# A change to a kernel

A Trainium2 kernel in Tile for eight cores. Each change is traced through the code before it is run; then its result is given, and at the end why.

## The inputs

From the reference program:

~~~python
kernel_name = 'mk_flamingo_gated_d1_seqx_r8_923132'
~~~

The reference program's inputs, by name, type and shape, before any split over the cores:

~~~text
x: bfloat16 [32, 64, 512]
ctx_4096: bfloat16 [32, 64, 512]
mask_1x1xSxS2_ff0: bfloat16 [1, 1, 64, 64]
g_xattn: bfloat16 [1]
g_ffn: bfloat16 [1]
L0_xattn_Wq: bfloat16 [4096, 512]
L0_xattn_Wk: bfloat16 [1024, 512]
L0_xattn_Wv: bfloat16 [1024, 512]
L0_xattn_Wo: bfloat16 [512, 4096]
L0_xattn_q_norm_w: bfloat16 [128]
L0_xattn_k_norm_w: bfloat16 [128]
L0_ffn_gate_w: bfloat16 [16, 512]
L0_ffn_w_gate_up: bfloat16 [16, 256, 512]
L0_ffn_w_down: bfloat16 [16, 512, 128]
L0_ffn_shared_w_gate_up: bfloat16 [1024, 512]
L0_ffn_shared_w_down: bfloat16 [512, 512]
~~~

## The kernel

This version passes the check below.

~~~python
from concourse import mybir
from concourse.masks import make_identity
import concourse.bass as bass
from concourse.libnrt import ArmIdentity
from concourse.kernels.custom_comms.operand import get_peer_info
BF = mybir.dt.bfloat16
F32 = mybir.dt.float32
FH = mybir.dt.float16
ALU = mybir.AluOpType
ACT = mybir.ActivationFunctionType
AX = mybir.AxisListType
PSUM = bass.MemoryType.PSUM
def input_shard_spec():
    C = ("core_a", "core_b", "hbm")
    return {
        "x": (C, None, None),
        "ctx_4096": (C, None, None),
        "L0_xattn_Wq": (C, None),
        "L0_xattn_Wv": (C, None),
        "L0_xattn_Wo": (None, C),
        "L0_ffn_w_gate_up": (C, None, None),
        "L0_ffn_w_down": (C, None, None),
        "L0_ffn_shared_w_gate_up": (C, None),
        "L0_ffn_shared_w_down": (C, None),
    }
def kernel(tc, ins, outs):
    nc = tc.nc
    out = outs[0]
    x, ctx = ins["x"], ins["ctx_4096"]
    Wq, Wk, Wv, Wo = (ins["L0_xattn_" + n] for n in ("Wq", "Wk", "Wv", "Wo"))
    GU, DN = ins["L0_ffn_w_gate_up"], ins["L0_ffn_w_down"]
    SGU, SD, GW = ins["L0_ffn_shared_w_gate_up"], ins["L0_ffn_shared_w_down"], ins["L0_ffn_gate_w"]
    mask = ins["mask_1x1xSxS2_ff0"]
    groups = [list(range(8))]
    NG = 8
    with (
        tc.sbuf_pool(name="per", bufs=1) as per,
        tc.sbuf_pool(name="wk", bufs=2) as wk,
        tc.tile_pool(name="psA", bufs=2, space=PSUM) as psA,
        tc.tile_pool(name="psB", bufs=1, space=PSUM) as psB,
    ):
        early_cm = tc.sbuf_pool(name="early", bufs=1)
        early = early_cm.__enter__()
        ctx_n = early.tile([128, 2, 512], BF, name="ctx_n")
        x_n = per.tile([128, 2, 512], BF, name="x_n")
        wq_n = early.tile([128, 4, 512], BF, name="wq_n")
        wk_n = early.tile([128, 4, 512], BF, name="wk_n")
        wks_n = early.tile([64, 512], BF, name="wks_n")
        wv_n = early.tile([128, 512], BF, name="wv_n")
        wo_n = early.tile([128, 4, 512], BF, name="wo_n")
        gu_n = early.tile([128, 4, 512], BF, name="gu_n")
        dn_n = early.tile([128, 2, 4, 128], BF, name="dn_n")
        sgu_n = early.tile([128, 512], BF, name="sgu_n")
        sd_n = early.tile([64, 512], BF, name="sd_n")
        gw_n = early.tile([16, 512], BF, name="gw_n")
        maskt = per.tile([128, 64], BF, name="maskt")
        nw = per.tile([128, 2], BF, name="nw")
        gts = per.tile([128, 2], BF, name="gts")
        ctx_r = ctx[:, :, :].rearrange("(t b) s d -> (b s) t d", b=2)
        x_r = x[:, :, :].rearrange("(t b) s d -> (b s) t d", b=2)
        wk_r = Wk[:, :].rearrange("(a p) f -> p a f", p=128)
        wq_r = Wq[:, :].rearrange("(a p) f -> p a f", p=128)
        pid = nc.scalar.partition_id()
        nc.scalar.dma_start(out=wks_n[:], in_=Wk[bass.ds(pid * 64 + 512, 64), :])
        nc.sync.dma_start(out=ctx_n[:], in_=ctx_r)
        nc.sync.dma_start(out=wk_n[:, 0:2, :], in_=wk_r[:, 0:2, :])
        nc.sync.dma_start(out=wv_n[:], in_=Wv[:, :])
        nc.sync.dma_start(out=wk_n[:, 2:4, :], in_=wk_r[:, 2:4, :])
        nc.sync.dma_start(out=wq_n[:, 0:2, :], in_=wq_r[:, 0:2, :])
        nc.sync.dma_start(out=x_n[:], in_=x_r)
        ET = mybir.EngineType
        order_cm = tc.manual_schedule(engines={ET.PE, ET.Activation, ET.DVE, ET.Pool})
        order_cm.__enter__()
        ident = per.tile([128, 128], BF, name="ident")
        make_identity(nc, ident[:])
        ones1 = per.tile([128, 1], BF, name="ones1")
        nc.vector.memset(ones1[:], 1.0)
        zer = early.tile([128, 512], BF, name="zer")
        nc.vector.memset(zer[:], 0.0)
        mhalf = per.tile([128, 8], F32, name="mhalf")
        nc.vector.memset(mhalf[:], -0.5)
        identh = per.tile([128, 128], FH, name="identh")
        nc.vector.tensor_copy(out=identh[:], in_=ident[:])
        iota = per.tile([128, 16], F32, name="iota")
        nc.gpsimd.iota(iota[:], [[1, 16]], base=0, channel_multiplier=0, allow_small_or_imprecise_dtypes=True)
        ptz = [per.tile([128, 2, 4, 128], FH, name=f"ptz{i}") for i in range(2)]
        rot = [0]
        inatt = []
        def big(shape, dt, name):
            if inatt:
                rot[0] = (rot[0] + 1) % 4 if inatt[0] else 2 + (rot[0] + 1) % 2
                if rot[0] < 2:
                    return psB.tile(shape, dt, name=name, tag=f"acc{rot[0]}")
                return psB.tile(shape, dt, name=name, tag="op", bufs=2)
            rot[0] = (rot[0] + 1) % 6
            if rot[0] < 2:
                return psA.tile(shape, dt, name=name, tag="big")
            if rot[0] < 4:
                return psB.tile(shape, dt, name=name, tag="op", bufs=2)
            return psB.tile(shape, dt, name=name, tag=("sp", "pt")[rot[0] - 4])
        def evac(out_ap, in_ap, eng):
            if eng == "v":
                return nc.vector.tensor_copy(out=out_ap, in_=in_ap)
            return nc.scalar.copy(out=out_ap, in_=in_ap)
        def tr4(dst, src, eng, dt=BF, rows=128):
            ps = big([128, 4, rows], dt, "ps_tr")
            for kb in range(4):
                nc.tensor.transpose(ps[:, kb, :], src[:, kb * 128:(kb + 1) * 128], (ident if dt == BF else identh)[0:rows, 0:rows])
            return evac(dst, ps[:], eng)
        def tr8(T, col, srcs, eng, dt=BF, tag=None):
            ps = psB.tile([128, 2, 4, 128], dt, name="ps_tr", tag=tag) if tag else big([128, 2, 4, 128], dt, "ps_tr")
            for a in range(2):
                for kb in range(4):
                    nc.tensor.transpose(ps[:, a, kb, :], srcs[a][:, kb * 128:(kb + 1) * 128], (ident if dt == BF else identh)[:])
            return evac(T[:, :, col:col + 256].rearrange("p k (a f) -> p a k f", f=128), ps[:], eng)
        wq_t = [early.tile([128, 4, 256], BF, name=f"wq_t{h}") for h in range(2)]
        wo_t = [early.tile([128, 2, 512], BF, name=f"wo_t{h}") for h in range(2)]
        wv_t = early.tile([128, 4, 128], BF, name="wv_t")
        gu_t = per.tile([128, 4, 512], BF, name="gu_t")
        m_t = per.tile([128, 1792], BF, name="m_t")
        wq_all = [per.tile([128, 8, 4, 256], BF, name=f"wq_all{h}") for h in range(2)]
        wo_all = [per.tile([128, 8, 2, 512], BF, name=f"wo_all{h}") for h in range(2)]
        wkT = early.tile([128, 4, 512], BF, name="wkT")
        wkT1 = early.tile([128, 8, 4, 64], BF, name="wkT1")
        wks_t = early.tile([128, 4, 64], BF, name="wks_t")
        wvT = early.tile([128, 8, 4, 128], BF, name="wvT")
        ctxT = early.tile([128, 4, 256], BF, name="ctxT")
        xT = per.tile([128, 4, 256], FH, name="xT")
        gT = per.tile([128, 4, 16], BF, name="gT")
        def gather(cc, dst, src, sem):
            return cc.remote_dma_broadcast_einops(dst, src, remote_sem=sem, repeat="R p f -> S p R f")
        def prep_wq(h):
            for a in range(2):
                g = tr4(wq_t[h][:, :, a * 128:(a + 1) * 128], wq_n[:, 2 * h + a, :], "vs"[a])
            return g
        def prep_wo(h, engs="vs"):
            for j in range(2):
                ps = big([128, 4, 128], BF, "ps_wo")
                for a in range(4):
                    nc.tensor.transpose(ps[:, a, :], wo_n[:, a, (2 * h + j) * 128:(2 * h + j + 1) * 128], ident[:])
                g = evac(wo_t[h][:, j, :], ps[:].rearrange("p a f -> p (a f)"), engs[j])
            return g
        def after(load, dep):
            tc.add_manual_dep(load.ins, dep.ins.name, mybir.DependencyInfo(mybir.DependencyClass.Sync, mybir.DependencyReason.DATA), reason="dma queue order")
        cc_cm = tc.collective(replica_groups=groups, shared_outs=[wq_all[0][:], wq_all[1][:], wo_all[0][:], wo_all[1][:], wvT[:], wkT1[:]], sems=6)
        cc = cc_cm.__enter__()
        def send(i, dst, src):
            inc = gather(cc, dst, src, cc.sems[i])
            cc.wait_inc(cc.sems[i], inc, acquire=[dst])
        def send_wq(h):
            send((0, 2)[h], wq_all[h][:].rearrange("p r k f -> p r (k f)"), wq_t[h][:].rearrange("p k f -> p (k f)"))
        def send_wo(h):
            send(3 + h, wo_all[h][:].rearrange("p r h f -> p r (h f)"), wo_t[h][:].rearrange("p h f -> p (h f)"))
        def warm(n):
            junk = psB.tile([128, 512], F32, name="junk", tag="sp")
            for _ in range(n):
                nc.tensor.matmul(junk[:], zer[:, 0:128], zer[:], start=True, stop=True)
        def ln_stats(src):
            st = wk.tile([128, 6], F32, name="st")
            mv = wk.tile([128, 2], F32, name="mv")
            rs = wk.tile([128, 1], F32, name="rs")
            nc.vector.bn_stats(out=st[:], in_=src)
            nc.vector.bn_aggr(out=mv[:], in_=st[:])
            nc.vector.tensor_scalar(out=rs[:], in0=mv[:, 1:2], scalar1=1e-5, scalar2=None, op0=ALU.add)
            nc.gpsimd.tensor_tensor(out=rs[:], in0=rs[:], in1=mhalf[:, 0:1], op=ALU.pow)
            return mv, rs
        def ln_apply(src, dst, mvrs):
            mv, rs = mvrs
            return nc.vector.tensor_scalar(out=dst, in0=src, scalar1=mv[:, 0:1], scalar2=rs[:], op0=ALU.subtract, op1=ALU.mult)
        def ln_lo(src, hi_part, mvrs, lo):
            mv, rs = mvrs
            f = wk.tile([128, 512], F32, name="lnf")
            nc.vector.tensor_scalar(out=f[:], in0=src, scalar1=mv[:, 0:1], scalar2=rs[:], op0=ALU.subtract, op1=ALU.mult)
            nc.gpsimd.tensor_tensor(out=lo, in0=f[:], in1=hi_part, op=ALU.subtract)
        xh = per.tile([128, 2, 512], FH, name="xh")
        wqk = per.tile([128, 1], F32, name="wqk")
        kT = per.tile([128, 8, 256], FH, name="kT")
        v_sb = per.tile([128, 2, 1024], FH, name="v_sb")
        kh = early.tile([128, 2, 1024], FH, name="kh")
        ksq = early.tile([128, 512], F32, name="ksq")
        kss = early.tile([128, 2, 8], F32, name="kss")
        kps = {}
        def k_mm(half, t):
            kp = psB.tile([128, 512], F32, name="kp", tag="op" if half else f"acc{t}", bufs=2 if half else None)
            for kb in range(4):
                w, o = (wkT1[:, :, kb, :], kp[:].rearrange("p (r f) -> p r f", r=8)) if half else (wkT[:, kb, :], kp[:])
                nc.tensor.matmul(o, ctxT[:, kb, t * 128:(t + 1) * 128], w, start=kb == 0, stop=kb == 3)
            kps[half, t] = kp
        def k_sq2(half):
            for t in range(2):
                for g in range(4):
                    nc.scalar.activation(out=ksq[:, g * 128:(g + 1) * 128], in_=kps[half, t][:, g * 128:(g + 1) * 128], func=ACT.Square, accum_out=kss[:, t, half * 4 + g:half * 4 + g + 1])
            ks = kss[:, :, half * 4:half * 4 + 4]
            nc.vector.tensor_scalar(out=ks, in0=ks, scalar1=1.0 / 128, scalar2=1e-5, op0=ALU.mult, op1=ALU.add)
            nc.gpsimd.tensor_tensor(out=ks, in0=ks, in1=mhalf[:].rearrange("p (t g) -> p t g", t=2), op=ALU.pow)
        def k_sq(half, t):
            kp = kps[half, t]
            for g in range(4):
                nc.scalar.activation(out=ksq[:, g * 128:(g + 1) * 128], in_=kp[:, g * 128:(g + 1) * 128], func=ACT.Square, accum_out=kss[:, t, half * 4 + g:half * 4 + g + 1])
            gs = slice(half * 4, half * 4 + 4)
            nc.vector.tensor_scalar(out=kss[:, t, gs], in0=kss[:, t, gs], scalar1=1.0 / 128, scalar2=1e-5, op0=ALU.mult, op1=ALU.add)
            nc.gpsimd.tensor_tensor(out=kss[:, t, gs], in0=kss[:, t, gs], in1=mhalf[:, 0:4], op=ALU.pow)
        def k_norm(half, t):
            hs = slice(half * 512, half * 512 + 512)
            gs = slice(half * 4, half * 4 + 4)
            return nc.vector.tensor_tensor(
                out=kh[:, t, hs].rearrange("p (g f) -> p g f", f=128),
                in0=kps[half, t][:].rearrange("p (g f) -> p g f", f=128),
                in1=kss[:, t, gs].unsqueeze(2).broadcast_to([128, 4, 128]), op=ALU.mult)
        def k_tr(half, t, name="ps_k"):
            gs = slice(half * 4, half * 4 + 4)
            ps = psB.tile([128, 4, 128], FH, name=name, tag="op" if half else f"acc{t}", bufs=2 if half else None)
            for g in range(4):
                nc.tensor.transpose(ps[:, g, :], kh[:, t, (half * 4 + g) * 128:(half * 4 + g + 1) * 128], identh[:])
            nc.vector.tensor_scalar(out=kT[:, gs, t * 128:(t + 1) * 128], in0=ps[:], scalar1=wqk[:], scalar2=None, op0=ALU.mult)
        def ffn_gu(a, eng):
            tr8(gu_t, a * 256, [gu_n[:, 2 * a, :], gu_n[:, 2 * a + 1, :]], eng)
        def ffn_dn(eng):
            ps = big([128, 8, 128], BF, "ps_dn")
            for e in range(2):
                for a in range(4):
                    nc.tensor.transpose(ps[:, e * 4 + a, :], dn_n[:, e, a, :], ident[:])
            evac(m_t[:, 768:1792].rearrange("p (a f) -> p a f", a=8), ps[:], eng)
        def v_proj(half, t, eng):
            hs = slice(half * 512, half * 512 + 512)
            vp = psB.tile([128, 512], F32, name="vp", tag=("sp", "pt")[t]) if half else psA.tile([128, 512], F32, name="vp", tag="big")
            for kb in range(4):
                nc.tensor.matmul(vp[:].rearrange("p (r f) -> p r f", r=4), ctxT[:, kb, t * 128:(t + 1) * 128], wvT[:, half * 4:half * 4 + 4, kb, :], start=kb == 0, stop=kb == 3)
            evac(v_sb[:, t, hs], vp[:], eng)
        warm(5)
        tr8(ctxT, 0, [ctx_n[:, 0, :], ctx_n[:, 1, :]], "v")
        def wk_tr(a, eng):
            tr4(wkT[:, :, a * 128:(a + 1) * 128], wk_n[:, a, :], eng)
        wk_tr(0, "s")
        wk_tr(1, "v")
        gate0 = tr4(wks_t[:], wks_n[:], "v", rows=64)
        send(5, wkT1[:].rearrange("p r k f -> p r (k f)"), wks_t[:].rearrange("p k f -> p (k f)"))
        with nc.allow_non_contiguous_dma(reason="tiny"):
            for c, n in enumerate(("q", "k")):
                after(nc.sync.dma_start(out=nw[:, c:c + 1], in_=ins[f"L0_xattn_{n}_norm_w"][:].unsqueeze(1)), gate0)
        tr4(wv_t[:], wv_n[:], "s")
        send(1, wvT[:].rearrange("p r k f -> p r (k f)"), wv_t[:].rearrange("p k f -> p (k f)"))
        wk_tr(2, "v")
        wk_tr(3, "s")
        prep_wq(0)
        send_wq(0)
        mvrs = [ln_stats(x_n[:, t, :]) for t in range(2)]
        for t in range(2):
            gate = ln_apply(x_n[:, t, :], xh[:, t, :], mvrs[t])
        for i in range(2):
            nc.gpsimd.memset(ptz[i][:], 0.0)
        mask2 = mask[:, :, :, :].rearrange("a b q k -> (a b q) k")
        with nc.allow_non_contiguous_dma(reason="tiny"):
            for d in (
                nc.sync.dma_start(out=wq_n[:, 2:4, :], in_=wq_r[:, 2:4, :]),
                nc.sync.dma_start(out=wo_n[:], in_=Wo[:, :].rearrange("(a p) f -> p a f", p=128)),
                nc.sync.dma_start(out=maskt[0:64, :], in_=mask2),
                nc.sync.dma_start(out=maskt[64:128, :], in_=mask2),
                nc.sync.dma_start(out=gts[:, 0:1], in_=ins["g_xattn"][:].unsqueeze(0).broadcast_to([128, 1])),
                nc.sync.dma_start(out=gts[:, 1:2], in_=ins["g_ffn"][:].unsqueeze(0).broadcast_to([128, 1])),
                nc.sync.dma_start(out=gu_n[:], in_=GU[:, :, :].rearrange("e (a p) f -> p (e a) f", p=128)),
            ):
                after(d, gate)
        k_mm(0, 0)
        k_mm(0, 1)
        k_sq2(0)
        nc.vector.tensor_tensor(out=wqk[:], in0=nw[:, 0:1], in1=nw[:, 1:2], op=ALU.mult)
        k_mm(1, 0)
        k_mm(1, 1)
        tr8(xT, 0, [xh[:, 0, :], xh[:, 1, :]], "v", dt=FH)
        k_sq2(1)
        v_proj(0, 0, "s")
        k_norm(0, 0)
        k_norm(0, 1)
        v_proj(0, 1, "v")
        v_proj(1, 0, "s")
        k_norm(1, 0)
        k_norm(1, 1)
        k_tr(0, 0)
        k_tr(0, 1)
        v_proj(1, 1, "s")
        k_tr(1, 0)
        k_tr(1, 1)
        oT = per.tile([128, 32, 256], FH, name="oT")
        acc = {}
        st_ = [dict() for _ in range(NG)]
        def hi(i):
            return i // 4, 2 * (i % 4)
        def q_mm(i, hp):
            half, s0 = hi(i)
            qp = psA.tile([128, 2, 256], F32, name="qp", tag="big")
            for j in range(2):
                for kb in range(4):
                    nc.tensor.matmul(qp[:, j, :], wq_all[half][:, s0 + hp, kb, j * 128:(j + 1) * 128], xT[:, kb, :], start=kb == 0, stop=kb == 3)
            st_[i]["qp", hp] = qp
        def q_ev(i, hp):
            d = st_[i]
            if hp == 0:
                d["q"] = wk.tile([128, 4, 4, 64], FH, name="q_sb")
                d["q2"] = wk.tile([128, 4, 4, 64], BF, name="q2")
            qv = d["qp", hp][:].rearrange("p j (b s) -> p j b s", s=64)
            qo = d["q"][:, :, hp * 2:hp * 2 + 2, :].rearrange("p b j s -> p j b s")
            return (nc.vector.tensor_copy if hp else nc.scalar.copy)(out=qo, in_=qv)
        def q_sq(i, hp):
            d = st_[i]
            nc.scalar.activation(out=d["q2"][:, :, hp * 2:hp * 2 + 2, :], in_=d["q"][:, :, hp * 2:hp * 2 + 2, :], func=ACT.Square)
        def s_mm(i):
            d = st_[i]
            _, s0 = hi(i)
            d["ssq"] = ssq = psB.tile([128, 8], F32, name="ssq", tag="acc1" if i > 2 else "pt")
            d["sp"] = sp = psB.tile([128, 8, 64], F32, name="sp", tag="sp")
            for hp in range(2):
                for b in range(4):
                    n = hp * 4 + b
                    nc.tensor.matmul(ssq[:, n:n + 1], d["q2"][:, b, hp * 2:hp * 2 + 2, :].rearrange("p j s -> p (j s)"), ones1[:], start=True, stop=True)
            for hp in range(2):
                for b in range(4):
                    n = hp * 4 + b
                    nc.tensor.matmul(sp[:, n, :], d["q"][:, b, hp * 2:hp * 2 + 2, :].rearrange("p j s -> p (j s)"), kT[:, s0 + hp, b * 64:(b + 1) * 64], start=True, stop=True)
        def bsl(t):
            return slice(0, 4) if t is None else slice(2 * t, 2 * t + 2)
        def hb(ap):
            return ap.rearrange("p (h b) -> p h b", b=4)
        def hbk(ap):
            return ap.rearrange("p (h b) k -> p h b k", b=4)
        def c_tiles(i):
            d = st_[i]
            if "rq" not in d:
                d["rq"] = wk.tile([128, 8], F32, name="rq")
                d["t1"] = wk.tile([128, 8, 64], F32, name="t1")
                d["nm"] = wk.tile([128, 8], F32, name="nm")
                d["ex"] = wk.tile([128, 8, 64], FH, name="ex")
                d["sm"] = wk.tile([128, 8], F32, name="sm")
                d["pr"] = wk.tile([128, 8, 64], FH, name="pr")
            return d
        def c_rq(i, t=None):
            d = c_tiles(i)
            rq, bs = hb(d["rq"][:])[:, :, bsl(t)], bsl(t)
            nc.vector.tensor_scalar(out=rq, in0=hb(d["ssq"][:])[:, :, bs], scalar1=128e-5, scalar2=None, op0=ALU.add)
            nc.gpsimd.tensor_tensor(out=rq, in0=rq, in1=hb(mhalf[:])[:, :, bs], op=ALU.pow)
        def bc(ap, t):
            return hb(ap)[:, :, bsl(t)].unsqueeze(3).broadcast_to([128, 2, 4 if t is None else 2, 64])
        def c_t1(i, t=None, eng=None):
            d = c_tiles(i)
            t1 = hbk(d["t1"][:])[:, :, bsl(t)]
            nc.vector.tensor_tensor(out=t1, in0=hbk(d["sp"][:])[:, :, bsl(t)], in1=bc(d["rq"][:], t), op=ALU.mult)
            (eng or nc.gpsimd).tensor_tensor(out=t1, in0=t1, in1=maskt[:].unsqueeze(1).unsqueeze(1).broadcast_to([128, 2, 4 if t is None else 2, 64]), op=ALU.add)
        def c_max(i, t=None):
            d = c_tiles(i)
            nc.vector.tensor_reduce(out=hb(d["nm"][:])[:, :, bsl(t)], in_=hbk(d["t1"][:])[:, :, bsl(t)], axis=AX.X, op=ALU.max)
        def c_sub(i, t=None, eng=None):
            d = c_tiles(i)
            t1 = hbk(d["t1"][:])[:, :, bsl(t)]
            (eng or nc.gpsimd).tensor_tensor(out=t1, in0=t1, in1=bc(d["nm"][:], t), op=ALU.subtract)
        def c_exp(i, t=None):
            d = c_tiles(i)
            nc.scalar.activation(out=hbk(d["ex"][:])[:, :, bsl(t)], in_=hbk(d["t1"][:])[:, :, bsl(t)], func=ACT.Exp)
        def c_sum(i, t=None):
            d = c_tiles(i)
            sm = hb(d["sm"][:])[:, :, bsl(t)]
            nc.vector.tensor_reduce(out=sm, in_=hbk(d["ex"][:])[:, :, bsl(t)], axis=AX.X, op=ALU.add)
        def c_rcp(i):
            sm = st_[i]["sm"]
            nc.vector.reciprocal(out=sm[:], in_=sm[:])
        def c_prm(i, t=None):
            d = c_tiles(i)
            nc.vector.tensor_tensor(out=hbk(d["pr"][:])[:, :, bsl(t)], in0=hbk(d["ex"][:])[:, :, bsl(t)], in1=bc(d["sm"][:], t), op=ALU.mult)
        def pt_mm(i, t=None):
            d = st_[i]
            tl = range(2) if t is None else [t]
            pt = psB.tile([128, 2, 2, 128], FH, name="pt", tag="pt")
            for tt in tl:
                for hp in range(2):
                    nc.tensor.transpose(pt[:, tt, hp, :], hbk(d["pr"][:])[:, hp, 2 * tt:2 * tt + 2, :].rearrange("p b k -> p (b k)"), identh[:])
            d["pt"] = pt
        def z_ev(i):
            pt, z = st_[i]["pt"], ptz[i % 2]
            for half in range(2):
                pp = slice(half * 64, half * 64 + 64)
                nc.scalar.copy(out=z[pp, :, :, pp], in_=pt[pp].rearrange("p t hp (j s) -> p t (hp j) s", s=64))
        def pv_mm(i, tl=(0, 1)):
            _, s0 = hi(i)
            z = ptz[i % 2]
            for t in tl:
                op_ = psB.tile([128, 4, 128], F32, name="op_", tag="op", bufs=2)
                for hp in range(2):
                    nc.tensor.matmul(op_[:, 2 * hp:2 * hp + 2, :], v_sb[:, t, (s0 + hp) * 128:(s0 + hp + 1) * 128], z[:, t, 2 * hp:2 * hp + 2, :], start=True, stop=True)
                st_[i]["op", t] = op_
        def o_ev(i, tl=(0, 1), eng="s"):
            for t in tl:
                evac(oT[:, i * 4:i * 4 + 4, t * 128:(t + 1) * 128], st_[i]["op", t][:], eng)
        def o_mm(t, i, j0=0, j1=4):
            half, s0 = hi(i)
            if t not in acc:
                acc[t] = psB.tile([128, 512], F32, name=f"at{t}", tag=f"acc{t}")
            for j in range(j0, j1):
                hd = i * 4 + j
                nc.tensor.matmul(acc[t][:], oT[:, hd, t * 128:(t + 1) * 128], wo_all[half][:, s0 + j // 2, j % 2, :], start=hd == 0, stop=hd == 31)
        late_ = {}
        def open_ffn():
            cc_cm.__exit__(None, None, None)
            early_cm.__exit__(None, None, None)
            late_["cm"] = tc.tile_pool(name="late", bufs=1, reuse_waits="tile")
            late_["p"] = late_["cm"].__enter__()
            late_["gu"] = gu_all = late_["p"].tile([128, 8, 4, 512], BF, name="gu_all")
            late_["m"] = m_all = late_["p"].tile([128, 8, 1792], BF, name="m_all")
            with tc.collective(replica_groups=groups, shared_outs=[gu_all[:], m_all[:]], sems=2, stream="ffn") as c2:
                inc2 = gather(c2, gu_all[:].rearrange("p r k f -> p r (k f)"), gu_t[:].rearrange("p k f -> p (k f)"), c2.sems[0])
                inc3 = gather(c2, m_all[:], m_t[:], c2.sems[1])
                c2.wait_inc(c2.sems[0], inc2, acquire=[gu_all[:]])
                c2.wait_inc(c2.sems[1], inc3, acquire=[m_all[:]])
        inatt.append(0)
        rot[0] = 0
        tg = per.tile([128, 2], F32, name="tg")
        q_mm(0, 0)
        q_ev(0, 0)
        q_mm(0, 1)
        q_ev(0, 1)
        q_sq(0, 0)
        inatt[0] = 1
        gate2 = prep_wq(1)
        send_wq(1)
        with nc.allow_non_contiguous_dma(reason="tiny"):
            for d in (
                nc.sync.dma_start(out=dn_n[:], in_=DN[:, :, :].rearrange("e (a p) f -> p e a f", p=128)),
                nc.sync.dma_start(out=sgu_n[:], in_=SGU[:, :]),
                nc.sync.dma_start(out=sd_n[:], in_=SD[:, :]),
                nc.sync.dma_start(out=gw_n[:], in_=GW[:, :]),
            ):
                after(d, gate2)
        q_sq(0, 1)
        q_mm(1, 0)
        q_ev(1, 0)
        s_mm(0)
        c_rq(0)
        q_mm(1, 1)
        q_ev(1, 1)
        q_sq(1, 0)
        c_t1(0, eng=nc.vector)
        q_sq(1, 1)
        q_mm(2, 0)
        q_ev(2, 0)
        prep_wo(0, "ss")
        s_mm(1)
        c_rq(1)
        c_max(0)
        c_sub(0, eng=nc.vector)
        send_wo(0)
        q_sq(2, 0)
        q_mm(2, 1)
        q_ev(2, 1)
        c_exp(0)
        q_sq(2, 1)
        c_t1(1, eng=nc.vector)
        prep_wo(1, "ss")
        send_wo(1)
        q_mm(3, 0)
        s_mm(2)
        c_rq(2)
        c_sum(0)
        c_rcp(0)
        c_prm(0)
        q_ev(3, 0)
        ffn_gu(0, "s")
        for i in range(3, NG):
            j1, j2, j3 = i - 1, i - 2, i - 3
            c_max(j2)
            c_sub(j2)
            if i > 4:
                c_sum(j3)
                c_rcp(j3)
                c_prm(j3)
            if i == 3:
                c_t1(j1)
                q_sq(i, 0)
                ffn_gu(1, "s")
                q_mm(i, 1)
                q_ev(i, 1)
                pt_mm(j3)
                c_exp(j2)
                q_sq(i, 1)
                z_ev(j3)
                ffn_dn("v")
                tr4(m_t[:, 0:512].rearrange("p (k f) -> p k f", k=4), sgu_n[:], "v")
                tr4(m_t[:, 512:768].rearrange("p (k f) -> p k f", k=4), sd_n[:], "v", rows=64)
                tr4(gT[:], gw_n[:], "v", rows=16)
                c_sum(1)
                c_rcp(1)
                c_prm(1)
                q_mm(4, 0)
                q_ev(4, 0)
            else:
                if i > 4:
                    q_mm(i, 0)
                    q_ev(i, 0)
                else:
                    q_mm(i, 1)
                pv_mm(i - 4)
                o_ev(i - 4)
                q_sq(i, 0)
                if i > 4:
                    q_mm(i, 1)
                q_ev(i, 1)
                c_t1(j1, eng=nc.vector)
                pt_mm(j3)
                q_sq(i, 1)
                z_ev(j3)
                c_exp(j2)
                o_mm(0, i - 4)
            s_mm(i)
            c_rq(i)
            if i == 5:
                nc.scalar.activation(out=tg[:], in_=gts[:], func=ACT.Tanh)
                open_ffn()
        late, late_cm, gu_all, m_all = late_["p"], late_["cm"], late_["gu"], late_["m"]
        at = acc
        inatt[0] = 0
        x1 = late.tile([128, 2, 512], F32, name="x1")
        x2h = xh
        x2T = xT
        x2l = late.tile([128, 2, 512], FH, name="x2l")
        x2lT = late.tile([128, 4, 256], FH, name="x2lT")
        cT = late.tile([16, 256], FH, name="cT")
        def ln2_a(t):
            nc.vector.scalar_tensor_tensor(out=x1[:, t, :], in0=at[t][:], scalar=tg[:, 0:1], in1=x_n[:, t, :], op0=ALU.mult, op1=ALU.add)
            return ln_stats(x1[:, t, :])
        def x2_tr(t, src, dst, engs="vs"):
            for h in range(2):
                ps = big([128, 2, 128], FH, "ps_x2")
                for k in range(2):
                    kb = 2 * h + k
                    nc.tensor.transpose(ps[:, k, :], src[:, t, kb * 128:(kb + 1) * 128], identh[:])
                evac(dst[:, 2 * h:2 * h + 2, t * 128:(t + 1) * 128], ps[:], engs[h])
        c_max(6)
        c_sub(6)
        c_sum(5)
        c_rcp(5)
        c_prm(5)
        c_t1(7, eng=nc.vector)
        c_max(7)
        c_sub(7)
        o_mm(1, 0)
        pv_mm(4)
        o_ev(4)
        o_mm(1, 1)
        pt_mm(5)
        c_exp(6)
        z_ev(5)
        c_sum(6)
        c_rcp(6)
        c_prm(6)
        o_mm(1, 2)
        pv_mm(5)
        o_ev(5)
        c_exp(7)
        c_sum(7)
        c_rcp(7)
        c_prm(7)
        o_mm(0, 4)
        pt_mm(6)
        z_ev(6)
        o_mm(1, 3)
        pv_mm(6)
        o_ev(6, eng="v")
        pt_mm(7)
        z_ev(7)
        o_mm(0, 5)
        pv_mm(7)
        o_ev(7, (0,))
        silu_warm = wk.tile([128, 1], F32, name="silu_warm")
        nc.scalar.activation(out=silu_warm[:], in_=mhalf[:, 0:1], func=ACT.Silu)
        o_ev(7, (1,), eng="v")
        o_mm(0, 6)
        o_mm(0, 7)
        mr0 = ln2_a(0)
        ln_apply(x1[:, 0, :], x2h[:, 0, :], mr0)
        for i in range(4, 7):
            o_mm(1, i)
        x2_tr(0, x2h, x2T)
        o_mm(1, 7)
        inatt.clear()
        def router_a(t):
            lp = psB.tile([128, 16], F32, name="lp", tag=f"acc{t}")
            for part in range(2):
                for kb in range(4):
                    nc.tensor.matmul(lp[:], (x2T, x2lT)[part][:, kb, t * 128:(t + 1) * 128], gT[:, kb, :], start=part + kb == 0, stop=part + kb == 4)
            lg = wk.tile([128, 16], F32, name="lg")
            nc.vector.tensor_copy(out=lg[:], in_=lp[:])
            mx = wk.tile([128, 8], F32, name="mx")
            ix = wk.tile([128, 8], mybir.dt.uint32, name="ix")
            ixf = wk.tile([128, 2], F32, name="ixf")
            nc.vector.max(out=mx[:], in_=lg[:])
            dd = wk.tile([128, 1], F32, name="dd")
            nc.vector.tensor_tensor(out=dd[:], in0=mx[:, 0:1], in1=mx[:, 1:2], op=ALU.subtract)
            nc.scalar.activation(out=dd[:], in_=dd[:], func=ACT.Tanh, scale=0.5)
            nc.vector.max_index(out=ix[:], in_max=mx[:], in_values=lg[:])
            nc.vector.tensor_copy(out=ixf[:], in_=ix[:, 0:2])
            w12 = wk.tile([128, 2], F32, name="w12")
            nc.gpsimd.tensor_scalar(out=w12[:, 0:1], in0=dd[:], scalar1=0.5, scalar2=0.5, op0=ALU.mult, op1=ALU.add)
            nc.gpsimd.tensor_scalar(out=w12[:, 1:2], in0=dd[:], scalar1=-0.5, scalar2=0.5, op0=ALU.mult, op1=ALU.add)
            c1 = wk.tile([128, 16], F32, name="c1")
            c2 = wk.tile([128, 16], F32, name="c2")
            cb = wk.tile([128, 16], FH, name="cb")
            nc.gpsimd.tensor_scalar(out=c1[:], in0=iota[:], scalar1=ixf[:, 0:1], scalar2=w12[:, 0:1], op0=ALU.is_equal, op1=ALU.mult)
            nc.gpsimd.tensor_scalar(out=c2[:], in0=iota[:], scalar1=ixf[:, 1:2], scalar2=w12[:, 1:2], op0=ALU.is_equal, op1=ALU.mult)
            nc.gpsimd.tensor_tensor(out=cb[:], in0=c1[:], in1=c2[:], op=ALU.add)
            return cb
        c_dram = [nc.dram_tensor(f"c_dram{t}", [16, 128], FH) for t in range(2)]
        c_all = wo_all[0][:].rearrange("p r h f -> p (r h f)")[:, 0:4096].bitcast(FH).rearrange("p (u e t) -> p u e t", u=2, e=16)
        def router_b(t, cb):
            ts = slice(t * 128, (t + 1) * 128)
            cp = big([16, 128], FH, "cp")
            nc.tensor.transpose(cp[:], cb[:], identh[:])
            nc.vector.tensor_copy(out=cT[:, ts], in_=cp[:])
            nc.sync.dma_start(out=c_dram[t][:, :], in_=cT[:, ts])
            nc.sync.dma_start(out=c_all[:, t], in_=c_dram[t][:, :].unsqueeze(0).broadcast_to([128, 16, 128]))
        wq_flat = [w[:].rearrange("p r k f -> p (r k f)") for w in wq_all]
        acts = wq_flat[1][:, 0:5120].rearrange("p (i t) -> p i t", t=256)
        tms, cbps = {}, {}
        def up(i, t=None):
            ts = slice(0, 256) if t is None else slice(t * 128, t * 128 + 128)
            n = ts.stop - ts.start
            gp = big([128, 2, n], F32, "gp")
            for j in range(2):
                for kb in range(4):
                    if i < 4:
                        w = m_all[:, j * 4 + i, kb * 128:(kb + 1) * 128]
                    else:
                        r, el = (i - 4) // 2, (i - 4) % 2
                        o = el * 256 + j * 128
                        w = gu_all[:, r, kb, o:o + 128]
                    nc.tensor.matmul(gp[:, j, :], w, x2T[:, kb, ts], start=kb == 0, stop=kb == 3)
            sg = wk.tile([128, 256], BF, name="sg", bufs=3)
            nc.scalar.activation(out=sg[:, ts], in_=gp[:, 0, :], func=ACT.Silu)
            nc.vector.tensor_tensor(out=acts[:, i, ts], in0=gp[:, 1, :], in1=sg[:, ts], op=ALU.mult)
        def combine(t, i0, i1):
            ts = slice(t * 128, (t + 1) * 128)
            nc.vector.tensor_tensor(out=acts[:, i0:i1, ts], in0=acts[:, i0:i1, ts], in1=c_all[:, t, i0 - 4:i1 - 4, :], op=ALU.mult)
        mr1 = ln2_a(1)
        up(0, 0)
        up(1, 0)
        up(2, 0)
        ln_apply(x1[:, 1, :], x2h[:, 1, :], mr1)
        for i in range(3, 6):
            up(i, 0)
        x2_tr(1, x2h, x2T, "ss")
        up(6, 0)
        ln_lo(x1[:, 0, :], x2h[:, 0, :], mr0, x2l[:, 0, :])
        up(7, 0)
        up(0, 1)
        up(1, 1)
        up(2, 1)
        up(3, 1)
        x2_tr(0, x2l, x2lT)
        ln_lo(x1[:, 1, :], x2h[:, 1, :], mr1, x2l[:, 1, :])
        up(4, 1)
        cb0 = router_a(0)
        up(5, 1)
        up(6, 1)
        up(7, 1)
        up(8)
        x2_tr(1, x2l, x2lT)
        up(9)
        router_b(0, cb0)
        cb1 = router_a(1)
        up(10)
        up(11)
        up(12)
        router_b(1, cb1)
        for i in range(13, 20):
            up(i)
            if i == 17:
                combine(0, 4, 16)
        combine(0, 16, 20)
        y_bf = wq_flat[1][:, 5120:6144].rearrange("p (t f) -> p t f", t=2)
        pieces = [(0, 0, 256), (0, 256, 256), (1, 0, 256), (1, 256, 256)]
        y_all, o = [], 0
        for _, _, cn in pieces:
            y_all.append(wq_flat[0][:, o:o + 8 * cn].rearrange("p (r f) -> p r f", r=8))
            o += 8 * cn
        out_r = out[:, :, :].rearrange("(r t b) s d -> t (b s) r d", t=2, b=2)
        def down(ps, t, c0, cn):
            for i in range(20):
                if i < 4:
                    r0, rn = c0 // 64, cn // 64
                    w = m_all[:, r0:r0 + rn, 512 + i * 64:512 + (i + 1) * 64]
                    o = ps.rearrange("p (r f) -> p r f", r=rn)
                else:
                    r, el = (i - 4) // 2, (i - 4) % 2
                    w = m_all[:, r, 768 + el * 512 + c0:768 + el * 512 + c0 + cn]
                    o = ps
                nc.tensor.matmul(o, acts[:, i, t * 128:(t + 1) * 128], w, start=i == 0, stop=i == 19)
        at_logical = {a.logical: a.pa for a in (ArmIdentity(k, n=128) for k in range(128))}
        def ship(cc, n, t, c0, cn):
            src = y_bf[:, t, c0:c0 + cn]
            for arm in tc.SwitchCoreId([ET.Pool, ET.SP], n=128):
                rank = arm.logical % 8
                base = arm.logical - rank
                root = at_logical[base]
                if rank:
                    peer = get_peer_info(arm.pa, root)
                    cc.remote_dma(y_all[n][:, rank, :], src, remote_sem=cc.sems[n], pid=root.pnc, routing_id=root.rid, dma_engine_mask=peer.peer_dma_mask)
                else:
                    if n == 0:
                        cc.wait_entry_barrier(synchronizes=[y_all[n]])
                    total = sum(get_peer_info(at_logical[base + r], root).peer_dma_mask.bit_count() for r in range(1, 8))
                    nc.sync.dma_start(out=out_r[t][:, 0, c0:c0 + cn], in_=src)
                    cc.wait_inc(cc.sems[n], total, acquire=[y_all[n]])
                    nc.sync.dma_start(out=out_r[t][:, 1:8, c0:c0 + cn], in_=y_all[n][:, 1:8, :])
        def finish_y(ps, t, c0, cn):
            nc.vector.scalar_tensor_tensor(out=y_bf[:, t, c0:c0 + cn], in0=ps, scalar=tg[:, 1:2], in1=x1[:, t, c0:c0 + cn], op0=ALU.mult, op1=ALU.add)
        with tc.collective(replica_groups=groups, shared_outs=y_all, sems=4, stream="out") as cc:
            for n, (t, c0, cn) in enumerate(pieces):
                yp = psB.tile([128, cn], F32, name="yp", tag=f"acc{n % 2}")
                down(yp[:], t, c0, cn)
                if n == 0:
                    combine(1, 4, 20)
                finish_y(yp[:], t, c0, cn)
                ship(cc, n, t, c0, cn)
        order_cm.__exit__(None, None, None)
        late_cm.__exit__(None, None, None)
~~~

## The check

Each version is built for the chip and then run in the instruction-level simulator with its race detector on. The run must end, and the outputs must be finite and agree with the reference within bounds. A version can fail by a data race, a semaphore race, a deadlock, NaN or inf, wrong values, a read of memory that it has not written, or a refusal by the build. The simulator fills memory that was never written with NaN and refuses most reads of bytes that still belong to an earlier tile. Tile gives a tile its slot at its first write; tiles of one tag take their slots in the order in which the code first writes them, while other ready work may be reordered; a deadlock over slots is found when the kernel is built. The race detector takes semaphore waits and drains, with what follows from them, as order. Queue order serves between TensorE's matmuls and transposes, except in the row-tile case below; on another engine it does not order a compute instruction's write after an earlier compute instruction's read, whatever the distance. It also counts as data races, when nothing orders them, two engines on one PSUM bank and 32-partition quadrant, reads included; two matmuls from different row tiles of one tiling mode into one bank and quadrant; and two Pool instructions in which different Q7 cores both read or both write the same 16 partitions, the cores being counted from each operand's start partition. A wait on an engine's compute instruction covers its earlier compute instructions. Most reads of SBUF or PSUM bytes last written under another tensor's name are refused, padding included.

## Change 1, to the kernel above

~~~diff
--- before.py
+++ after.py
@@ -83,7 +83,7 @@
         nc.vector.tensor_copy(out=identh[:], in_=ident[:])
         iota = per.tile([128, 16], F32, name="iota")
         nc.gpsimd.iota(iota[:], [[1, 16]], base=0, channel_multiplier=0, allow_small_or_imprecise_dtypes=True)
-        ptz = [per.tile([128, 2, 4, 128], FH, name=f"ptz{i}") for i in range(2)]
+        ptz = [per.tile([128, 4, 128], FH, name=f"ptz{i}") for i in range(2)]
         rot = [0]
         inatt = []
         def big(shape, dt, name):
@@ -247,8 +247,6 @@
         mvrs = [ln_stats(x_n[:, t, :]) for t in range(2)]
         for t in range(2):
             gate = ln_apply(x_n[:, t, :], xh[:, t, :], mvrs[t])
-        for i in range(2):
-            nc.gpsimd.memset(ptz[i][:], 0.0)
         mask2 = mask[:, :, :, :].rearrange("a b q k -> (a b q) k")
         with nc.allow_non_contiguous_dma(reason="tiny"):
             for d in (
@@ -375,16 +373,16 @@
             d["pt"] = pt
         def z_ev(i):
             pt, z = st_[i]["pt"], ptz[i % 2]
-            for half in range(2):
-                pp = slice(half * 64, half * 64 + 64)
-                nc.scalar.copy(out=z[pp, :, :, pp], in_=pt[pp].rearrange("p t hp (j s) -> p t (hp j) s", s=64))
+            nc.scalar.copy(out=z[:], in_=pt[:].rearrange("p t hp f -> p (t hp) f"))
         def pv_mm(i, tl=(0, 1)):
             _, s0 = hi(i)
             z = ptz[i % 2]
             for t in tl:
                 op_ = psB.tile([128, 4, 128], F32, name="op_", tag="op", bufs=2)
                 for hp in range(2):
-                    nc.tensor.matmul(op_[:, 2 * hp:2 * hp + 2, :], v_sb[:, t, (s0 + hp) * 128:(s0 + hp + 1) * 128], z[:, t, 2 * hp:2 * hp + 2, :], start=True, stop=True)
+                    for b in range(2):
+                        pp = slice(b * 64, b * 64 + 64)
+                        nc.tensor.matmul(op_[:, 2 * hp:2 * hp + 2, pp], v_sb[pp, t, (s0 + hp) * 128:(s0 + hp + 1) * 128], z[pp, 2 * t + hp, :].rearrange("p (j s) -> p j s", s=64), start=True, stop=True)
                 st_[i]["op", t] = op_
         def o_ev(i, tl=(0, 1), eng="s"):
             for t in tl:
~~~

### Trace

1. The diff, hunk by hunk.
   - Hunk 1: `ptz` tiles in pool `per` go from `[128, 2, 4, 128]` FH to `[128, 4, 128]` FH, from 2048 to 1024 bytes per partition each.
   - Hunk 2: the two `nc.gpsimd.memset(ptz[i][:], 0.0)` go.
   - Hunk 3, `z_ev`: two half-partition ScalarE copies become one 128-partition copy from tag "pt" in `psB` to `ptz[i % 2]`.
   - Hunk 3, `pv_mm`: each matmul with K=128 becomes two with K=64, on partitions 0-63 and 64-127, both writing `op_` (tag "op", bufs=2). No semaphore, tag or bank count is edited.

2. Size. Two tiles shrink by 1024 bytes each, so SBUF use falls and no space check can be hurt.

3. Does the lost memset leave unwritten bytes to be read? `z[:]` is `[128, 4, 128]`, and `nc.scalar.copy(out=z[:], in_=pt[:]...)` writes all 512 elements per partition. In `pt_mm(i)` with `t=None`, `tl` is 0, 1 and `hp` is 0, 1, so four transposes fill all of `pt` `[128, 2, 2, 128]`. The first `z_ev(0)` stands in the i == 3 trip, before `pv_mm(0)` at i == 4. In the tail, `z_ev(7)` writes `ptz[1]` before `pv_mm(7)`. Every byte is written under the name it is read by.

4. Removed block and its neighbours. On Pool, the `pow` of `ln_stats` now precedes the `pow` of `k_sq2`. They touch `rs` and `kss`, with Tile's dependencies on those tiles. The old waits of the copies on the memset served only the zeros, which are no longer used.

5. Is the `z_ev` copy legal? ScalarE reads FH in PSUM and writes SBUF at partition 0. `p t hp f -> p (t hp) f` gives `[128, 4, 128]`, matching `z`. Reuse of `ptz[i % 2]` two trips later is write-after-read against TensorE, which Tile guards from the access history.

6. Does the arithmetic agree? After the transpose of `pr`, partitions of `pt` are (b k) and the free index is (j s). The old `z` held batch b's block at partitions `b*64..` and columns `b*64..`, with zeros elsewhere. So the old output at row `2hp+j`, column `b*64+s` summed only over partitions of batch b. The new matmul sums `v_sb[pp, t, ...]` against `z[pp, 2 * t + hp, :]` viewed as `[64, 2, 64]`, into `op_[:, 2hp:2hp+2, pp]`, shape `[128, 2, 64]`. For t=0, hp=1, b=1: z row 1, output rows 2-3, columns 64-127. For t=1, hp=1, b=0: z row 3, output rows 2-3, columns 0-63. Shapes and values match.

7. Does a repeated `start=True` in one bank destroy earlier sums? Each output column is written by one matmul with no later addition, and the clear touches bits, not data. The columns of b=0 and b=1 are disjoint, so nothing is lost this way.

8. Which array rows do the two matmuls use? The Trainium skill on TensorE says the row position comes from where `lhsT` and `rhs` start in SBUF. For b=0 that is partition 0 with K=64; for b=1 it is partition 64 with K=64. These are two row tiles, (0, 0) and (64, 0), of one tiling mode.

9. Where do they write? `op_` is `[128, 4, 128]` F32, 2048 bytes per partition, exactly one bank. Both matmuls have M=128 and therefore write all four quadrants. So for i=0, t=0, hp=0 the b=0 and b=1 matmuls land in the same bank and quadrants, issued back to back.

10. Does anything order them? Both are on TensorE and neither reads the other's output, so no semaphore wait comes between them. The Trainium skill's PSUM page says different row tiles may not access one bank at the same time, that software must keep them apart, and that doing so raises the collision error. Queue order serves TensorE except across row tiles of one tiling mode in one bank and quadrant, so it does not close this. Disjoint columns do not help, because the conflict is per bank and quadrant. Every pair in a call repeats it: t in 0, 1 and hp in 0, 1 give four b=0/b=1 pairs, and hp=0,b=1 followed by hp=1,b=0 crosses tiles too.

11. Do earlier matmuls show the same shape? `rows=64` and `rows=16` transposes start at partition 0 only, so they use one row tile.

12. Weighing. The data flow, shapes and coverage close. The row-tile conflict in `op_` does not: it is present from the first `pv_mm(0)` on every schedule. The forecast is a data race reported on the PSUM bank of `op_`.

Verdict before the run: it fails with a data race (chance of passing: 5 in 100).

### Result

The version failed with a data race.

~~~text
concourse.bass_interp.WorkerRaceCondition: Worker process crashed during simulation: 1 (exit code 1), 3 (exit code 1), 4 (exit code 1), 7 (exit code 1)
Worker 1 raised bass_rust.PsumBankConflict: PSUM bank conflict (core 0): PE WRITE(op__721) and the earlier PE WRITE(op__721) both use PSUM bank 4, partitions 0-31, and nothing orders them: the earlier instruction is PE instruction #620 and engine PE is only synchronized with PE instructions through #538. PSUM collision: two Tensor Engine matmuls from different row tiles (stationary operands at SBUF partitions 0 and 64, tiling mode 64x128) write the same PSUM bank quadrant (partitions 0-127 and 0-127) without ordering. The PE array runs different row tiles of one tiling mode concurrently; on tr [cut]
Prior Instruction I-722 :  PE Matmult wait:S[Activation_88]>=45 out=[dt.float32@op__721_set:[[512, 128], [128, 2], [1, 64]]] in=[dt.float16@ptz0_150_set:[[512, 64], [1, 128]], dt.float16@v_sb_176_set:[[2048, 64], [1, 128]]] start_tensor_calc=True stop_tensor_calc=True tile_size=(64, 128) tile_position=(0, 0) ldweights=False  layer=timed_kernel
Current Instruction I-723 :  PE Matmult out=[dt.float32@op__721_set+64:[[512, 128], [128, 2], [1, 64]]] in=[dt.float16@ptz0_150_set+32768:[[512, 64], [1, 128]], dt.float16@v_sb_176_set+131072:[[2048, 64], [1, 128]]] start_tensor_calc=True stop_tensor_calc=True tile_size=(64, 128) tile_position=(64, 0) ldweights=False  layer=timed_kernel
Prior Instruction Traceback:
File "kernel.py", line 496, in kernel
pv_mm(i - 4)
File "kernel.py", line 385, in pv_mm
nc.tensor.matmul(op_[:, 2 * hp:2 * hp + 2, pp], v_sb[pp, t, (s0 + hp) * 128:(s0 + hp + 1) * 128], z[pp, 2 * t + hp, :].rearrange("p (j s) -> p j s", s=64), start=True, stop=True)
~~~

## Trying a fix

Steps 8 to 10 found this fault. Instructions I-722 and I-723 are the b=0 and b=1 matmuls, at tile positions (0, 0) and (64, 0), both writing `op__721` in bank 4. One bank per `b` instead of per `t` keeps the row tiles apart.

~~~diff
--- before.py
+++ after.py
@@ -378,14 +378,15 @@
             _, s0 = hi(i)
             z = ptz[i % 2]
-            for t in tl:
-                op_ = psB.tile([128, 4, 128], F32, name="op_", tag="op", bufs=2)
-                for hp in range(2):
-                    for b in range(2):
-                        pp = slice(b * 64, b * 64 + 64)
-                        nc.tensor.matmul(op_[:, 2 * hp:2 * hp + 2, pp], v_sb[pp, t, (s0 + hp) * 128:(s0 + hp + 1) * 128], z[pp, 2 * t + hp, :].rearrange("p (j s) -> p j s", s=64), start=True, stop=True)
-                st_[i]["op", t] = op_
+            for b in tl:
+                pp = slice(b * 64, b * 64 + 64)
+                op_ = psB.tile([128, 4, 2, 64], F32, name="op_", tag="op", bufs=2)
+                for t in range(2):
+                    for hp in range(2):
+                        nc.tensor.matmul(op_[:, 2 * hp:2 * hp + 2, t, :], v_sb[pp, t, (s0 + hp) * 128:(s0 + hp + 1) * 128], z[pp, 2 * t + hp, :].rearrange("p (j s) -> p j s", s=64), start=True, stop=True)
+                st_[i]["op", b] = op_
         def o_ev(i, tl=(0, 1), eng="s"):
-            for t in tl:
-                evac(oT[:, i * 4:i * 4 + 4, t * 128:(t + 1) * 128], st_[i]["op", t][:], eng)
+            for b in tl:
+                dst = oT[:, i * 4:i * 4 + 4, :].rearrange("p h (t b s) -> p h t b s", t=2, b=2)[:, :, :, b, :]
+                evac(dst, st_[i]["op", b][:], eng)
         def o_mm(t, i, j0=0, j1=4):
             half, s0 = hi(i)
~~~

Each `op_` tile now takes four matmuls of one row tile, and its slot is reused only after its evacuation. It still holds 4 * 2 * 64 fp32 values, 2048 bytes, in the same two slots. `o_ev` puts batch half `b` at columns `t * 128 + b * 64`, and both halves are emitted before `o_mm` reads them. The remaining risk is the strided write into `oT` or a second hidden fault, and it is small. Chance of passing: 88 in 100.

The patched version passed the check.

The run confirms that the patched version passes the simulator's check, but it was not run on a chip. The patch cures the fault: each `op_` tile now receives matmuls of one row tile only, and its bank goes to a later tile only after the evacuation. The full-width `z_ev` copy and the K=64 products stay. Given up is an overlap: `o_mm(0, 7)` needed only `o_ev(7, (0,))` and now also needs `o_ev(7, (1,), eng="v")`, since both write its columns of `oT`.

## Why change 1 failed

The deciding rule is in the check and in the Trainium skill's PSUM page: different row tiles of one tiling mode may not write one bank and quadrant at once, and it counts bank and quadrant, not columns. Before the change each PV matmul used all 128 partitions, hence one row tile, and queue order was enough.

A chip can meet this fault too: that page reports error 1004 on trn2 at four or more fp32 columns per matmul, and these write 2 × 64 = 128. This kernel on a chip: not run.

The trace in hindsight. Steps 8 to 10 decided it. The patched version keeps the full-width `z_ev` copy and the removal of the memsets, and its pass bears out steps 3 and 5 in the simulator.

To carry over. When two matmuls of one tiling mode use different row tiles, as when a contraction is split over partition halves, check whether they write one PSUM bank and quadrant with no wait between them, even at disjoint columns.
